# Weight-block sums of the paired shared MLP moved from VectorE to GpSimd

A Trainium2 kernel in raw Bass, reviewed for correctness before it was run.

## The reference

~~~python
import numpy as np
import jax
import jax.numpy as jnp
def _softmax(x, axis=-1):
    return jax.nn.softmax(x, axis=axis)
def _gelu(x):
    return jax.nn.gelu(x, approximate=True)
def _silu(x):
    return jax.nn.silu(x)
def _sigmoid(x):
    return jax.nn.sigmoid(x)
def _layernorm(x, axis=-1, eps=1e-05):
    m = jnp.mean(x, axis=axis, keepdims=True)
    v = jnp.var(x, axis=axis, keepdims=True)
    return (x - m) / jnp.sqrt(v + eps)
def _scatter_add(tgt, idx, src, axis=0):
    return tgt.at[idx].add(src)
def _segment_sum(src, seg, n):
    return jax.ops.segment_sum(src, seg, n)
kernel_name = 'mk_cond_resid_d4_seqx_r4_a94a6c'
def setup_inputs(seed: int=0):
    np.random.seed(seed)
    _w = jnp.asarray
    def _rec_inputs():
        import jax
        import jax.numpy as jnp
        _rk = jax.random.key(seed)
        x = 7.22e-05 + 1 * jax.random.normal(jax.random.fold_in(_rk, 1), (4, 512, 256), jnp.float32)
        _lenS = 512 - jax.random.randint(jax.random.fold_in(_rk, 7), (4,), 0, max(1, 512 // 4) + 1, jnp.int32)
        _lenS2 = 512 - jax.random.randint(jax.random.fold_in(_rk, 8), (4,), 0, max(1, 512 // 4) + 1, jnp.int32)
        cond_8 = -0.104238 + 1.01173 * jax.random.normal(jax.random.fold_in(_rk, 11), (4, 8), jnp.float32)
        return (x, cond_8)
    x, cond_8 = _rec_inputs()
    def _L0_cond_setup():
        import jax, jax.numpy as jnp
        import numpy as np
        TOP_K = 2
        NUM_MOE_LAYERS = 12
        def _gemma_mlp(x, gate_w, up_w, down_w):
            g = jnp.einsum('bsh,hi->bsi', x, gate_w)
            u = jnp.einsum('bsh,hi->bsi', x, up_w)
            return jnp.einsum('bsi,ih->bsh', jax.nn.gelu(g, approximate=True) * u, down_w)
        key = jax.random.key(seed)
        ks = jax.random.split(key, 8)
        B, S, H, I, E = (32, 64, 256, 1024, 8)
        std = 0.02
        return {'x': jax.random.normal(ks[0], (B, S, H), jnp.float32), 'router_logits': jax.random.normal(ks[1], (B, E), jnp.float32), 'skill_gate': jax.random.normal(ks[2], (E, H, I), jnp.float32) * std, 'skill_up': jax.random.normal(ks[3], (E, H, I), jnp.float32) * std, 'skill_down': jax.random.normal(ks[4], (E, I, H), jnp.float32) * std, 'shared_gate': jax.random.normal(ks[5], (H, I), jnp.float32) * std, 'shared_up': jax.random.normal(ks[6], (H, I), jnp.float32) * std, 'shared_down': jax.random.normal(ks[7], (I, H), jnp.float32) * std}
    _L0_cond_all = _L0_cond_setup()
    _L0_cond_in = {k: v for k, v in _L0_cond_all.items() if k in ('skill_gate', 'skill_up', 'skill_down', 'shared_gate', 'shared_up', 'shared_down')}
    del _L0_cond_all
    def _L1_cond_setup():
        import jax, jax.numpy as jnp
        import numpy as np
        B, S, D = (16, 512, 256)
        E, H = (8, 512)
        key = jax.random.key(seed)
        ks = jax.random.split(key, 8)
        scale = 0.02
        x = jax.random.normal(ks[0], (B, S, D), dtype=jnp.float32)
        opcode_onehot = jax.random.uniform(ks[1], (B, E), dtype=jnp.float32)
        W_up = jax.random.normal(ks[2], (E, H, D), dtype=jnp.float32) * scale
        b_up = jnp.zeros((E, H), dtype=jnp.float32)
        W_gate = jax.random.normal(ks[3], (E, H, D), dtype=jnp.float32) * scale
        b_gate = jnp.zeros((E, H), dtype=jnp.float32)
        W_down = jax.random.normal(ks[4], (E, D, H), dtype=jnp.float32) * scale
        b_down = jnp.zeros((E, D), dtype=jnp.float32)
        return {'x': x, 'opcode_onehot': opcode_onehot, 'W_up': W_up, 'b_up': b_up, 'W_gate': W_gate, 'b_gate': b_gate, 'W_down': W_down, 'b_down': b_down}
    _L1_cond_all = _L1_cond_setup()
    _L1_cond_in = {k: v for k, v in _L1_cond_all.items() if k in ('W_up', 'b_up', 'W_gate', 'b_gate', 'W_down', 'b_down')}
    del _L1_cond_all
    def _L2_cond_setup():
        import jax, jax.numpy as jnp
        import numpy as np
        key = jax.random.key(seed)
        k1, k2, k3, k4, k5 = jax.random.split(key, 5)
        B, N, T, O, G = (32, 64, 256, 256, 8)
        x = jax.random.normal(k1, (B, N, T), dtype=jnp.float32)
        y = jax.random.uniform(k2, (B, G), dtype=jnp.float32)
        weight = jax.random.normal(k3, (G, O, T), dtype=jnp.float32) * (1.0 / np.sqrt(T))
        mask = jax.random.uniform(k4, (O, T), dtype=jnp.float32)
        bias = jax.random.normal(k5, (O,), dtype=jnp.float32)
        return {'x': x, 'y': y, 'weight': weight, 'mask': mask, 'bias': bias}
    _L2_cond_all = _L2_cond_setup()
    _L2_cond_in = {k: v for k, v in _L2_cond_all.items() if k in ('weight', 'mask', 'bias')}
    del _L2_cond_all
    def _L3_cond_setup():
        import jax, jax.numpy as jnp
        import numpy as np
        R = 16
        ALPHA = 32.0
        SCALING = ALPHA / R
        key = jax.random.key(seed)
        ks = jax.random.split(key, 6)
        B, T, C, O, E = (16, 375, 256, 256, 8)
        x = jax.random.normal(ks[0], (B, T, C), dtype=jnp.float32)
        w = jax.random.uniform(ks[1], (B, E), dtype=jnp.float32)
        W_base = jax.random.normal(ks[2], (O, C), dtype=jnp.float32) * 0.02
        b_base = jax.random.normal(ks[3], (O,), dtype=jnp.float32) * 0.02
        As = jax.random.normal(ks[4], (E, R, C), dtype=jnp.float32) * 0.02
        Bs = jax.random.normal(ks[5], (E, O, R), dtype=jnp.float32) * 0.02
        return {'x': x, 'w': w, 'W_base': W_base, 'b_base': b_base, 'As': As, 'Bs': Bs}
    _L3_cond_all = _L3_cond_setup()
    _L3_cond_in = {k: v for k, v in _L3_cond_all.items() if k in ('W_base', 'b_base', 'As', 'Bs')}
    del _L3_cond_all
    return {'x': x, 'cond_8': cond_8, 'L0_cond_skill_gate': _L0_cond_in['skill_gate'], 'L0_cond_skill_up': _L0_cond_in['skill_up'], 'L0_cond_skill_down': _L0_cond_in['skill_down'], 'L0_cond_shared_gate': _L0_cond_in['shared_gate'], 'L0_cond_shared_up': _L0_cond_in['shared_up'], 'L0_cond_shared_down': _L0_cond_in['shared_down'], 'L1_cond_W_up': _L1_cond_in['W_up'], 'L1_cond_b_up': _L1_cond_in['b_up'], 'L1_cond_W_gate': _L1_cond_in['W_gate'], 'L1_cond_b_gate': _L1_cond_in['b_gate'], 'L1_cond_W_down': _L1_cond_in['W_down'], 'L1_cond_b_down': _L1_cond_in['b_down'], 'L2_cond_weight': _L2_cond_in['weight'], 'L2_cond_mask': _L2_cond_in['mask'], 'L2_cond_bias': _L2_cond_in['bias'], 'L3_cond_W_base': _L3_cond_in['W_base'], 'L3_cond_b_base': _L3_cond_in['b_base'], 'L3_cond_As': _L3_cond_in['As'], 'L3_cond_Bs': _L3_cond_in['Bs']}
def reference(x, cond_8, L0_cond_skill_gate, L0_cond_skill_up, L0_cond_skill_down, L0_cond_shared_gate, L0_cond_shared_up, L0_cond_shared_down, L1_cond_W_up, L1_cond_b_up, L1_cond_W_gate, L1_cond_b_gate, L1_cond_W_down, L1_cond_b_down, L2_cond_weight, L2_cond_mask, L2_cond_bias, L3_cond_W_base, L3_cond_b_base, L3_cond_As, L3_cond_Bs):
    import jax
    import jax.numpy as jnp
    def _L0_cond_ref(x, router_logits, skill_gate, skill_up, skill_down, shared_gate, shared_up, shared_down):
        import jax, jax.numpy as jnp
        import numpy as np
        TOP_K = 2
        NUM_MOE_LAYERS = 12
        def _gemma_mlp(x, gate_w, up_w, down_w):
            g = jnp.einsum('bsh,hi->bsi', x, gate_w)
            u = jnp.einsum('bsh,hi->bsi', x, up_w)
            return jnp.einsum('bsi,ih->bsh', jax.nn.gelu(g, approximate=True) * u, down_w)
        B = x.shape[0]
        E = skill_gate.shape[0]
        rw = jax.nn.softmax(router_logits.astype(jnp.float32), axis=-1)
        w, sel = jax.lax.top_k(rw, TOP_K)
        w = w / w.sum(axis=-1, keepdims=True)
        w = w.astype(x.dtype)
        scale = 1.0 / NUM_MOE_LAYERS
        w = scale * w + (1.0 - scale) * jax.lax.stop_gradient(w)
        dense_w = jnp.zeros((B, E), x.dtype).at[jnp.arange(B)[:, None], sel].add(w)
        def step(acc, params):
            g, u, d, we = params
            return (acc + we[:, None, None] * _gemma_mlp(x, g, u, d), None)
        out, _ = jax.lax.scan(step, jnp.zeros_like(x), (skill_gate, skill_up, skill_down, dense_w.T))
        out = out + _gemma_mlp(x, shared_gate, shared_up, shared_down)
        return out
    def _L1_cond_ref(x, opcode_onehot, W_up, b_up, W_gate, b_gate, W_down, b_down):
        import jax, jax.numpy as jnp
        import numpy as np
        B, S, D = (16, 512, 256)
        E, H = (8, 512)
        expert = jnp.argmax(opcode_onehot, axis=-1)
        wu, bu = (W_up[expert], b_up[expert])
        wg, bg = (W_gate[expert], b_gate[expert])
        wd, bd = (W_down[expert], b_down[expert])
        up = jnp.einsum('bsd,bhd->bsh', x, wu) + bu[:, None, :]
        gate = jnp.einsum('bsd,bhd->bsh', x, wg) + bg[:, None, :]
        hidden = jax.nn.silu(up) * gate
        out = jnp.einsum('bsh,bdh->bsd', hidden, wd) + bd[:, None, :]
        return out
    def _L2_cond_ref(x, y, weight, mask, bias):
        import jax, jax.numpy as jnp
        import numpy as np
        masked_w = weight * mask[None, :, :]
        w_bot = jnp.einsum('bg,got->bot', y, masked_w)
        return jnp.einsum('bnt,bot->bno', x, w_bot) + bias
    def _L3_cond_ref(x, w, W_base, b_base, As, Bs):
        import jax, jax.numpy as jnp
        import numpy as np
        R = 16
        ALPHA = 32.0
        SCALING = ALPHA / R
        out = jnp.einsum('btc,oc->bto', x, W_base) + b_base
        h = jnp.einsum('btc,erc->bter', x, As)
        lora = jnp.einsum('bter,eor,be->bto', h, Bs, w)
        return out + lora * SCALING
    x = x + _L0_cond_ref(x, cond_8, L0_cond_skill_gate, L0_cond_skill_up, L0_cond_skill_down, L0_cond_shared_gate, L0_cond_shared_up, L0_cond_shared_down)
    x = x + _L1_cond_ref(x, cond_8, L1_cond_W_up, L1_cond_b_up, L1_cond_W_gate, L1_cond_b_gate, L1_cond_W_down, L1_cond_b_down)
    x = x + _L2_cond_ref(x, cond_8, L2_cond_weight, L2_cond_mask, L2_cond_bias)
    x = x + _L3_cond_ref(x, cond_8, L3_cond_W_base, L3_cond_b_base, L3_cond_As, L3_cond_Bs)
    return x
_drawn_inputs = setup_inputs
def setup_inputs(seed=0):
    import zlib
    import numpy as np
    out = dict(_drawn_inputs(seed))
    spreads = {'L1_cond_b_up': (0.0, 0.8), 'L1_cond_b_gate': (0.0, 0.8), 'L1_cond_b_down': (0.0, 0.1)}
    factors = {'L3_cond_b_base': 6.989}
    for name, (base, spread) in spreads.items():
        noise = np.random.default_rng([zlib.crc32(name.encode()), seed]).standard_normal(out[name].shape)
        drawn = base * np.exp(spread * noise) if base else spread * noise
        out[name] = jnp.asarray(drawn.astype(out[name].dtype))
    for name, factor in factors.items():
        out[name] = (out[name] * factor).astype(out[name].dtype)
    return out
~~~

## The kernel before

This version passed the check below.

Parts that the change does not touch are left out, as marked.

~~~python
import numpy as np
import concourse.bass as bass
from concourse import mybir
from contextlib import ExitStack
F32 = mybir.dt.float32
F32R = mybir.dt.float32r
I32 = mybir.dt.int32
U32 = mybir.dt.uint32
ALU = mybir.AluOpType
ACT = mybir.ActivationFunctionType
AX = mybir.AxisListType
P = 128
B, S, D = 4, 512, 256
E = 8
I0 = 1024
H1 = 512
R = 16
KD = D // P
NQ = S // P
MLP_CHUNKS = I0 // P
CH = 3 * MLP_CHUNKS
C1 = H1 // P
PIECES = CH // 2
RAW_SLOTS = 3
W_SLOTS = 4
KIND = 2 * 3
SCALE = 1.0 / 12
LORA_SCALE = 32.0 / R
PICK = 5 + E
HALF = S // 2
PREP_AT = {3: "route", 8: "bias"}
PREPS = ["x"] + [PREP_AT[i] for i in sorted(PREP_AT)]
X_TURN_AT = {4: 1, 7: 2, 9: 3}
X_HI_AT = {5: 1, 8: 2, 10: 3}
X_LO_AT = {6: 1, 9: 2, 12: 3}
# ... lines 36 to 40 left out
OUT_AT = 8
C_AT = 11
CA_AT = CH - 1
XSUM_AT = 14
TURN_AT = 15
SPLIT_AHEAD = 2
WARM = 6
C_PLACE = {2: 1, 3: 3}
OUT_PLACE = 7
X1_PLACE = 2
XSUM_PLACE = 8
PAIR_TURN = {1: 0, 2: 1, 4: 2, 6: 3}
PAIR_TURN_AT = {2: 0, 3: 1, 5: 2, 7: 3}
REST_TURN = {9: 0, 11: 1, 13: 2, 14: 3}
REST_LO_AT = {10: 0, 12: 1, 14: 2, 15: 3}
# ... lines 56 to 61 left out
PAIR = 2
SKILL = 2 * MLP_CHUNKS
L1_PLACE = {1: 5, 2: 5, 3: 4}
X2_PLACE = {2: 6, 3: 5}
HIDDENS = [0, CH, 2 * CH + C1, 2 * CH + C1 + SKILL + C1, 2 * CH + C1 + 2 * (SKILL + C1)]
PAIR_FROM = HIDDENS[PAIR] + MLP_CHUNKS + C1
PAIR_TO = HIDDENS[PAIR + 1]
PRODUCTS, COPIES, SUMS, PARTS = 7, 3, 4, 3
# ... lines 70 to 86 left out
ROUTE_STEPS = 13
A_STEPS = E + 3
# ... lines 89 to 102 left out
PAIR_PIECES = [("skill", 0), ("skill", 2), ("skill", 4), ("pair", 0), ("skill", 6), ("skill", 8), ("pair", 2), ("skill", 10),
               ("pair", 4), ("skill", 12), ("pair", 6), ("skill", 14)] + [("skill", SKILL + c) for c in range(0, SKILL, 2)]
def pair_raw_slot(j):
    return (j + 2) % RAW_SLOTS
def pair_raw_uses(j):
    return raw_uses(1, (9, 10, 11)[j % RAW_SLOTS]) + j // RAW_SLOTS + 1
def piece_of(kind, c):
    return PAIR_PIECES.index((kind, c - c % 2))
def build(nc, t):
    ctx = ExitStack()
    with ctx:
        def sb(name, shape, dt=F32):
            return ctx.enter_context(nc.sbuf_tensor(name, shape, dt))
        def sem(name):
            return ctx.enter_context(nc.semaphore(name))
# ... lines 118 to 199 left out
        bias_dram = nc.dram_tensor("bias_rows", (B, D), F32, kind="Internal").ap()
        bank_a = [ctx.enter_context(nc.psum_tensor(f"bank_a{n}", [P, S], F32)) for n in range(2)]
        bank_b = [ctx.enter_context(nc.psum_tensor(f"bank_b{n}", [P, S], F32)) for n in range(2)]
        out0 = ctx.enter_context(nc.psum_tensor("out0", [P, KD, S], F32))
        tail = ctx.enter_context(nc.psum_tensor("tail", [P, KD, S], F32))
# ... lines 205 to 305 left out
        def combined(x, n):
            return x[:, n % 2, (n // 2) * S:(n // 2 + 1) * S]
        def wait(eng, semaphore, value):
            if not (isinstance(value, int) and value <= 0):
                eng.wait_ge(semaphore, value)
        def batch_cols(b):
            return bass.ds(b * S, S)
        PHASE = [(res_hi, res_lo, n) for n in range(2)] + [(w_hi, w_lo, n) for n in range(2, W_SLOTS)]
        AFTER_PAIR = [(res_hi, res_lo, 0), (w_hi, w_lo, 0), (w_hi, w_lo, 2), (w_hi, w_lo, 3), (w_hi, w_lo, 1), (res_hi, res_lo, 1)]
# ... lines 315 to 324 left out
        def _(sp):
            def load_piece(p, after, gate, up, down):
                s, c = raw_slot(p), (2 * p) % MLP_CHUNKS
                if after is not None:
                    sp.wait_ge(split_lo, after)
                cols = slice(c * P, (c + 2) * P)
                for n, w in ((0, gate), (2, up)):
                    sp.dma_start(raw[:, s, n:n + 2, :],
                                 w.rearrange("(k p) i -> p k i", p=P)[:, :, cols]).then_inc(raw_in[s], 16)
                for c2 in range(2):
                    sp.dma_start(raw[:, s, 4:6, c2 * P:(c2 + 1) * P],
                                 down[(c + c2) * P:(c + c2 + 1) * P, :]
                                 .rearrange("p (j d) -> p j d", j=KD)).then_inc(raw_in[s], 16)
            shared = [t["L0_cond_shared_" + n] for n in ("gate", "up", "down")]
            skill = [t["L0_cond_skill_" + n] for n in ("gate", "up", "down")]
# ... lines 340 to 353 left out
            def load_x(b):
                blocks = t["x"][b].rearrange("(n j) (k q i) -> q j k n i", j=32, q=4, i=32)
                for q in range(4):
                    sp.dma_start(early[32 * q:32 * (q + 1), b * NQ * D:(b + 1) * NQ * D]
                                 .rearrange("j (k n i) -> j k n i", k=KD, i=32), blocks[q]).then_inc(x_in[b], 16)
            for k in range(KD):
                cols = slice(k * P, (k + 1) * P)
                sp.dma_start(x_nat[:, 0, :, cols], x_rows[0][:, :, cols]).then_inc(x0_in[k], 16)
            for c in range(2):
                cols = slice(c * P, (c + 1) * P)
# ... lines 364 to 371 left out
            load_x(1)
            sp.wait_ge(chosen_ready, 1)
            expert_pieces(0, 0, {1: lambda: load_x(2), 2: lambda: load_x(3)})
            free = ((l3_turn, 2),
                    (tail_free, PREPS.index("bias") + 1),
                    (l3_lo, 1))
            def load_first_l1(n):
                sp.wait_ge(*free[n])
                load_l1(sp.value_load(chosen[0:1, 2:3], min_val=0, max_val=E - 1), *l1_weights[n])
            expert_pieces(0, 1, {0: lambda: load_first_l1(0), 1: lambda: load_first_l1(1), 2: lambda: load_first_l1(2)})
            for p in range(1, 4):
                last = max(q for q in range(1, PIECES) if raw_slot(q) == raw_slot(p))
                load_piece(p, splits_done(0, 2 * last + 1), *shared)
            sp.wait_ge(turn_f, 3 * C1)
            e = sp.value_load(chosen[0:1, 5:6], min_val=0, max_val=E - 1)
            for raw1, name in l1_weights:
                load_l1(e, raw1, name)
            expert_pieces(1, 0)
            expert_pieces(1, 1)
            def later_l1(b):
                sp.wait_ge(turn_f, 3 * C1 * b)
                e = sp.value_load(chosen[0:1, 3 * b + 2:3 * b + 3], min_val=0, max_val=E - 1)
                for raw1, name in l1_weights:
                    load_l1(e, raw1, name)
            def later_piece(j, gate, up, down):
                slot, (kind, c) = pair_raw_slot(j), PAIR_PIECES[j]
                if j < RAW_SLOTS:
                    sp.wait_ge(split_lo, splits_done(1, 2 * (9 + j) + 1))
                elif PAIR_PIECES[j - RAW_SLOTS][0] == "skill":
                    sp.wait_ge(split_lo, splits_done(PAIR, PAIR_PIECES[j - RAW_SLOTS][1] + 1))
                else:
                    sp.wait_ge(pair_w_lo, PARTS * (PAIR_PIECES[j - RAW_SLOTS][1] + 1) + 2)
                m = c % MLP_CHUNKS
                cols = slice(m * P, (m + 2) * P)
                for n, w in ((0, gate), (2, up)):
                    sp.dma_start(raw[:, slot, n:n + 2, :],
                                 w.rearrange("(k p) i -> p k i", p=P)[:, :, cols]).then_inc(raw_in[slot], 16)
                for c2 in range(2):
                    sp.dma_start(raw[:, slot, 4:6, c2 * P:(c2 + 1) * P],
                                 down[(m + c2) * P:(m + c2 + 1) * P, :]
                                 .rearrange("p (j d) -> p j d", j=KD)).then_inc(raw_in[slot], 16)
            def later_skill(b, n):
                e = sp.value_load(chosen[0:1, 3 * b + n:3 * b + n + 1], min_val=0, max_val=E - 1)
                return [w[bass.ds(e, 1)].rearrange("a r c -> (a r) c") for w in skill]
            for j, (kind, c) in enumerate(PAIR_PIECES):
                if kind == "skill" and c % MLP_CHUNKS == 0:
                    rows = later_skill(PAIR + c // SKILL, c % SKILL // MLP_CHUNKS)
                later_piece(j, *(rows if kind == "skill" else shared))
                if j == 4:
                    later_l1(PAIR)
                if j == 13:
                    later_l1(PAIR + 1)
            for h in range(2):
                sp.wait_ge(out_ready, 2 * (B - 1) + 1 + 2 * h)
                sp.dma_start(t["out"][B - 1].rearrange("(q p) d -> p q d", q=NQ)[:, 2 * h:2 * h + 2],
                             out_sb[:, 2 * h:2 * h + 2, :]).then_inc(last_stored, 16)
            sp.wait_ge(last_stored, 32)
        @block.gpsimd
        def _(pool):
            pool.dma_start(logits[:, :], t["cond_8"]).then_inc(cond_in, 16)
            nc.gpsimd.memset(ident[:, :], 0.0).then_inc(const_pool, 1)
            pool.wait_ge(const_pool, 1)
            nc.gpsimd.affine_select(out=ident[:, :], in_=ident[:, :], compare_op=ALU.not_equal, fill=1.0, base=0,
                                    pattern=[[-1, P]], channel_multiplier=1).then_inc(const_pool, 1)
            pool.wait_ge(split_lo, 2)
            base_blocks = t["L3_cond_W_base"].rearrange("(n j) (k q i) -> q j k n i", j=32, q=4, i=32)
            b3_blocks = t["L3_cond_Bs"].rearrange("(q e) (n j) r -> q e j n r", q=4, j=32)
# ... lines 439 to 445 left out
            for e in range(E):
                pool.dma_start(y_rows[e * R:(e + 1) * R, :],
                               t["cond_8"][:, e:e + 1].rearrange("b e -> e b").broadcast_to([R, B]),
                               allow_slow_non_contiguous=True).then_inc(y_in, 16)
            pool.dma_start(a3, t["L3_cond_As"].rearrange("e r c -> (e r) c")).then_inc(l3_in, 16)
            row = lambda name: t[name].rearrange("(a n) -> a n", a=1)
            pool.dma_start(bias3_b[:, :], row("L3_cond_b_base").broadcast_to([B, D])).then_inc(rows_moved, 16)
            pool.dma_start(bias2_rows, row("L2_cond_bias").broadcast_to([P, D])).then_inc(l3_in, 16)
            pool.dma_start(bias2[:, :], t["L2_cond_bias"].rearrange("(k p) -> p k", p=P),
                           allow_slow_non_contiguous=True).then_inc(l3_in, 16)
            pool.dma_start(mask_nat[:, :].rearrange("p (k d) -> p k d", k=KD),
                           t["L2_cond_mask"].rearrange("(k p) d -> p k d", p=P)).then_inc(w2_in, 16)
            pool.wait_ge(tail_ready, PREPS.index("x") + 1)
            pool.wait_ge(x_turn, B - 1)
            for k in range(KD):
                pool.dma_start(w2_raw[:, :, k * D:(k + 1) * D],
                               t["L2_cond_weight"][:, k * P:(k + 1) * P, :].rearrange("g p d -> p g d")).then_inc(w2_in, 16)
            def load_biases(b):
                e = pool.value_load(chosen[0:1, bass.ds(b * 3 + 2, 1)], min_val=0, max_val=E - 1)
                for n, name in enumerate(("b_up", "b_gate", "b_down")):
                    width = KD if n == 2 else C1
                    pool.dma_start(bias1_raw[:, n * C1:n * C1 + width], t["L1_cond_" + name][bass.ds(e, 1)]
                                   .rearrange("a (c p) -> p (a c)", p=P), allow_slow_non_contiguous=True)\
                        .then_inc(bias1_in, 16)
            def store(b):
                pool.wait_ge(out_ready, 2 * (b + 1))
                pool.dma_start(t["out"][bass.ds(b, 1)].rearrange("a (q p) d -> p (a q) d", q=NQ),
                               out_sb[:, :, :]).then_inc(rows_moved, 16)
            pool.wait_ge(chosen_ready, 1)
            load_biases(0)
            pool.wait_ge(bias_row_ready, 1)
            pool.dma_start(bias_dram, bias_row[:, :]).then_inc(bias_rows_out, 16)
            pool.wait_ge(bias_rows_out, 16)
            pool.dma_start(bias_all[:, :, :].rearrange("p b d -> p (b d)"),
                           bias_dram.rearrange("(a b) d -> a (b d)", a=1).broadcast_to([P, B * D])).then_inc(bias_rows_in, 16)
            for b in range(1, B):
                store(b - 1)
                pool.wait_ge(bias1_staged, b)
                load_biases(b)
            pool.wait_ge(rows_moved, 16 * B)
        @block.scalar
        def _(act):
            def split(b, i):
                if b >= PAIR:
                    return later_split(b, i)
                p = i // 2
                act.wait_ge(raw_in[raw_slot(p)], 64 * raw_uses(b, p))
                if i - W_SLOTS >= 2:
                    wait(act, down_done, hiddens_before(b) + hidden_of(b, i - W_SLOTS) + 1)
                elif not first(b):
                    last = max(c for c in range(CH) if c >= 2 and (c - i) % W_SLOTS == 0)
                    act.wait_ge(down_done, hiddens_before(b) - CH + last + 1)
                nc.scalar.activation(split_slots(i)[0], raw[:, raw_slot(p), :, (i % 2) * P:(i % 2 + 1) * P],
                                     ACT.Copy).then_inc(split_hi, 1)
            def later_split(b, i):
                c = i + (b - PAIR) * SKILL
                j = piece_of("skill", c)
                act.wait_ge(raw_in[pair_raw_slot(j)], 64 * pair_raw_uses(j))
                if c in (2, 3):
                    act.wait_ge(down_done, hiddens_before(1) + hidden_of(1, 18 + c) + 1)
                elif 4 <= c < MLP_CHUNKS + 2:
                    act.wait_ge(down_done, hiddens_before(PAIR) + hidden_of(PAIR, c - 4) + 1)
                elif MLP_CHUNKS + 2 <= c <= SKILL:
                    act.wait_ge(down_done, hiddens_before(PAIR) + hidden_of(PAIR, c - 2) + 1)
                elif c == SKILL + 1:
                    act.wait_ge(pair_product, PRODUCTS * (MLP_CHUNKS - 1))
                elif c in (SKILL + 2, SKILL + 3):
                    act.wait_ge(pair_product, PRODUCTS * MLP_CHUNKS)
                    act.wait_ge(pair_down, 2 * (MLP_CHUNKS - 2))
                elif c == SKILL + 4:
                    act.wait_ge(pair_down, 2 * MLP_CHUNKS)
                elif c == SKILL + 5:
# ... lines 518 to 522 left out
            def activate(b, n, func, bias=None):
                g = hiddens_before(b) + n
                act.wait_ge(a_ready, g + 1)
                wait(act, hid_lo_ready, same_tile_before(g) + 1)
                if g == PAIR_TO + 1:
                    act.wait_ge(pair_hid, 2 * MLP_CHUNKS)
                kw = {} if bias is None else {"bias": bias}
                nc.scalar.activation(hid[:, tile_of(g)], bank_a[tile_of(g)][:, :], func, **kw).then_inc(act_ready, 1)
            def hidden_hi(b, n):
                g = hiddens_before(b) + n
                act.wait_ge(hid_ready, g + 1)
                wait(act, down_done, same_tile_before(g) + 1)
                if g == PAIR_TO + 1:
                    act.wait_ge(pair_down, 2 * MLP_CHUNKS)
# ... lines 537 to 558 left out
            def beside_l1(c):
# ... lines 560 to 563 left out
                if c == 3:
                    pair_main_hi(0)
            def pair_raw(m):
                j = piece_of("pair", m)
                return raw[:, pair_raw_slot(j), :, (m % 2) * P:(m % 2 + 1) * P], raw_in[pair_raw_slot(j)], 64 * pair_raw_uses(j)
            def pair_main_hi(m):
                blocks, landed, count = pair_raw(m)
                act.wait_ge(landed, count)
                if m == 0:
                    act.wait_ge(down_done, hiddens_before(PAIR))
                elif m == 1:
                    act.wait_ge(down_done, PAIR_FROM)
                else:
                    act.wait_ge(pair_product, PRODUCTS * (m - 1))
                nc.scalar.activation(w_hi_blocks[:, main_blocks(m)], blocks[:, 0:4], ACT.Copy).then_inc(pair_w_hi, 1)
                wait(act, pair_down, 2 * (m - 2))
                nc.scalar.activation(w_hi_blocks[:, down_blocks(m)], blocks[:, 4:6], ACT.Copy).then_inc(pair_w_hi, 1)
            def pair_sums_hi(m):
                act.wait_ge(pair_w_sum, SUMS * (m + 1))
                nc.scalar.activation(w_hi_blocks[:, sum_blocks(m)], sums[:, :, :], ACT.Copy).then_inc(pair_w_hi, 1)
            def pair_hidden_hi(m, n):
                act.wait_ge(pair_hid, 2 * m + n + 1)
                wait(act, pair_down, 2 * m - n)
                if m == 0 and n == 0:
                    act.wait_ge(tail_ready, tails_before(PAIR) + product_of(PAIR, "out"))
                full, hi, _ = pair_tiles[n]
                nc.scalar.activation(hi, full, ACT.Copy).then_inc(pair_hid_hi, 1)
            def pair_unit(m):
# ... lines 592 to 610 left out
                act.wait_ge(pair_product, PRODUCTS * m + 3)
                wait(act, pair_hid_lo, 2 * m)
                if m == 0:
                    act.wait_ge(xs_lo_ready, 4 * PAIR)
# ... lines 615 to 625 left out
                act.wait_ge(pair_product, PRODUCTS * m + 6)
                wait(act, pair_hid_lo, 2 * m - 1)
                nc.scalar.activation(act_o[:, :], bank_x[:, :], ACT.Gelu_apprx_tanh).then_inc(pair_gelu, 1)
                hidden_hi(PAIR, n)
# ... lines 630 to 735 left out
            act.wait_ge(second_in, 32)
            nc.scalar.activation(res_hi[:, 1, 0:4], raw[:, raw_slot(0), 0:4, P:2 * P], ACT.Copy).then_inc(second_hi, 1)
            act.wait_ge(route_step, 3)
            nc.scalar.activation(expo[:, :], logits[:, :], ACT.Exp, bias=neg_max[:, :],
# ... lines 740 to 750 left out
        def _(dve):
# ... lines 752 to 808 left out
            def a2_step_n(b, n):
                wait(dve, a2_step, b * A_STEPS + n)
                if n == 0:
                    dve.wait_ge(w2_in, 48)
# ... lines 813 to 838 left out
            def x_sum(b):
                for k in range(KD):
                    cols = batch_cols(b)
                    nc.vector.tensor_tensor(xs[:, k], x_lo[:, k, cols].bitcast(F32), x_hi[:, k, cols].bitcast(F32),
                                            ALU.add).then_inc(xsum_ready, 1)
            def x1(b):
                dve.wait_ge(down_done, hiddens_before(b))
# ... lines 846 to 848 left out
                for k in range(KD):
                    nc.vector.tensor_tensor(xs[:, k], sums_of(b - 1)[:, k, :], xs[:, k], ALU.add).then_inc(xs_ready, 1)
                residual_lo(b, 0)
            def x2(b, n_last):
                dve.wait_ge(down_done, hiddens_before(b) + n_last + 1)
                for k in range(KD):
                    nc.vector.scalar_tensor_tensor(xs[:, k], spare_of(b)[:, k, :], bias1[:, 2 * C1 + k:2 * C1 + k + 1],
                                                   xs[:, k], ALU.add, ALU.add).then_inc(xs_ready, 1)
                residual_lo(b, 1)
            def output_rows(b, q, tiles, sums):
                row = bias_all[:, bass.ds(b - 1, 1)].broadcast_to([P, tiles, D])
                nc.vector.tensor_tensor(out_sb[:, q:q + tiles], sums.rearrange("p (q d) -> p q d", q=tiles), row,
                                        ALU.add).then_inc(out_ready, 1)
            def output(b):
                dve.wait_ge(bias_rows_in, 16)
# ... lines 864 to 869 left out
            def end_sum(stage, h, k, products, out):
                if stage == 0:
                    return nc.vector.tensor_tensor(out, half(products, k, h), half(xs, k, h), ALU.add)
                return nc.vector.scalar_tensor_tensor(out, half(products, k, h), bias1[:, 2 * C1 + k:2 * C1 + k + 1],
                                                      half(xs, k, h), ALU.add, ALU.add)
            def end_highs(stage, products, done):
                for k in range(KD):
                    dve.wait_ge(*done[k])
                    end_sum(stage, 0, k, products, half(xs_hi, k, 0)).then_inc(end_hi, 1)
            def end_floats(stage, h, products, done=None):
                for k in range(KD):
                    if done:
                        dve.wait_ge(*done[k])
                    end_sum(stage, h, k, products, half(xs, k, h)).then_inc(end_f, 1)
            def end_lows(stage, h):
# ... lines 885 to 892 left out
            def last_tail():
# ... lines 894 to 896 left out
                for m in range(2 * C1):
# ... lines 898 to 900 left out
                    nc.vector.scalar_tensor_tensor(hid[slot], bank_b[half_bank(m)][:, 0:HALF], bias1[:, C1 + c:C1 + c + 1],
                                                   hid[slot], ALU.add, ALU.mult).then_inc(hid_ready, 1)
                    if m in meanwhile:
                        meanwhile[m]()
# ... lines 905 to 1058 left out
            def beside_l1(c):
                if c == 0:
                    dve.wait_ge(rows_moved, 16 * PAIR)
                    nc.vector.tensor_tensor(out_pair, x_lo[:, :, 2 * S:3 * S].bitcast(F32), x_hi[:, :, 2 * S:3 * S].bitcast(F32),
                                            ALU.add).then_inc(t_step, 1)
                    for k, place in enumerate((c3[:, :], sums_flat)):
                        nc.vector.tensor_tensor(place, x_lo[:, k, 3 * S:].bitcast(F32), x_hi[:, k, 3 * S:].bitcast(F32),
                                                ALU.add).then_inc(t_step, 1)
                elif c == 1:
                    dve.wait_ge(t_step, 3)
                    nc.vector.tensor_tensor(t_tiles[0], out_pair[:, 0], c3[:, :], ALU.subtract).then_inc(t_step, 1)
                    nc.vector.tensor_tensor(t_tiles[2], sums_flat, c3[:, :], ALU.subtract).then_inc(t_step, 1)
                elif c == 2:
                    dve.wait_ge(t_step, 5)
                    nc.vector.scalar_tensor_tensor(t_tiles[1], t_tiles[0], -1.0, sums_flat, ALU.mult, ALU.subtract)\
                        .then_inc(t_step, 1)
                    dve.wait_ge(t_step, 6)
                    nc.vector.scalar_tensor_tensor(t_tiles[3], t_tiles[1], -1.0, out_pair[:, 1], ALU.mult, ALU.subtract)\
                        .then_inc(t_step, 1)
                    combined_lo((0, 2), 0)
                else:
                    combined_lo((1, 3), 2)
                    pair_main_lo(0)
            def combined_lo(which, before):
                for n in which:
                    before += 1
                    dve.wait_ge(t_hi, before)
                    nc.vector.tensor_tensor(combined(x_lo, n), t_tiles[n], combined(x_hi, n).bitcast(F32), ALU.subtract)\
                        .then_inc(t_lo, 1)
            def pair_raw(m):
                j = piece_of("pair", m)
                return raw[:, pair_raw_slot(j), :, (m % 2) * P:(m % 2 + 1) * P], raw_in[pair_raw_slot(j)], 64 * pair_raw_uses(j)
            def pair_sums(m):
                blocks, landed, count = pair_raw(m)
                done = SUMS * m
                dve.wait_ge(landed, count)
                wait(dve, pair_w_lo, PARTS * m)
                nc.vector.tensor_tensor(sums[:, 0], blocks[:, 2], blocks[:, 3], ALU.add).then_inc(pair_w_sum, 1)
                nc.vector.tensor_tensor(sums[:, 2], blocks[:, 0], blocks[:, 2], ALU.add).then_inc(pair_w_sum, 1)
                dve.wait_ge(pair_w_sum, done + 1)
                nc.vector.tensor_tensor(sums[:, 1], sums[:, 0], blocks[:, 0], ALU.add).then_inc(pair_w_sum, 1)
                dve.wait_ge(pair_w_sum, done + 3)
                nc.vector.tensor_tensor(sums[:, 3], sums[:, 1], blocks[:, 1], ALU.add).then_inc(pair_w_sum, 1)
            def pair_main_lo(m):
                blocks, _, _ = pair_raw(m)
                for n, (part, place) in enumerate(((blocks[:, 0:4], main_blocks(m)), (blocks[:, 4:6], down_blocks(m)))):
                    dve.wait_ge(pair_w_hi, PARTS * m + n + 1)
                    nc.vector.tensor_tensor(w_lo_blocks[:, place], part, w_hi_blocks[:, place].bitcast(F32), ALU.subtract)\
                        .then_inc(pair_w_lo, 1)
            def pair_sums_lo(m):
                dve.wait_ge(pair_w_hi, PARTS * (m + 1))
                nc.vector.tensor_tensor(w_lo_blocks[:, sum_blocks(m)], sums[:, :, :], w_hi_blocks[:, sum_blocks(m)].bitcast(F32),
                                        ALU.subtract).then_inc(pair_w_lo, 1)
            def pair_hidden_lo(m, n):
                dve.wait_ge(pair_hid_hi, 2 * m + n + 1)
                full, hi, lo = pair_tiles[n]
                nc.vector.tensor_tensor(lo, full, hi.bitcast(F32), ALU.subtract).then_inc(pair_hid_lo, 1)
            def pair_unit(m):
                n = hidden_of(PAIR, MLP_CHUNKS + m)
                dve.wait_ge(pair_product, PRODUCTS * m + 2)
                dve.wait_ge(pair_copy, COPIES * m + 1)
                nc.vector.tensor_tensor(first_copy, bank_y[:, :], first_copy, ALU.add).then_inc(pair_sum, 1)
                if m:
                    pair_hidden_lo(m - 1, 0)
                    pair_hidden_lo(m - 1, 1)
                if m + 1 < MLP_CHUNKS:
                    pair_sums(m + 1)
                    pair_main_lo(m + 1)
                else:
                    split(PAIR + 1, 0)
                if m == 1:
                    weights_split_lo(PAIR, 3, ca_hi, ca_lo, tail[:, 1, :])
                dve.wait_ge(pair_product, PRODUCTS * m + 5)
                dve.wait_ge(pair_copy, COPIES * m + 3)
                nc.vector.tensor_tensor(high_sum, bank_x[:, :], high_sum, ALU.add).then_inc(pair_sum, 1)
                if m + 1 < MLP_CHUNKS:
                    pair_sums_lo(m + 1)
                    split(PAIR, MLP_CHUNKS + m + 1)
                else:
                    split(PAIR + 1, 1)
                if m == 0:
                    weights_split_lo(PAIR, 2, a2_hi, a2_lo, a2[:, :])
                    output(PAIR)
                if m in PAIR_TURN_AT:
                    turn_chunk_lo(PAIR, PAIR_TURN_AT[m])
                if m in PAIR_TURN:
                    turn_chunk(PAIR, PAIR_TURN[m])
                hidden(PAIR, n, weight=mine[:, 1:2])
                dve.wait_ge(pair_product, PRODUCTS * m + 7)
                dve.wait_ge(pair_copy, COPIES * m + 2)
                nc.vector.tensor_tensor(low_sum, bank_y[:, :], low_sum, ALU.add).then_inc(pair_sum, 1)
                dve.wait_ge(pair_gelu, 2 * m + 2)
                dve.wait_ge(pair_sum, 3 * m + 2)
                nc.vector.scalar_tensor_tensor(act_o[:, :], high_sum, -1.0, act_o[:, :], ALU.mult, ALU.mult).then_inc(pair_hid, 1)
                dve.wait_ge(pair_sum, 3 * m + 3)
                nc.vector.scalar_tensor_tensor(low_sum, low_sum, -1.0, first_copy, ALU.mult, ALU.mult).then_inc(pair_hid, 1)
                hidden_lo(PAIR, n)
            def pair_head():
                b = PAIR
                for i in range(MLP_CHUNKS):
                    n = hidden_of(b, i)
                    if i == 0:
                        stage_mine(b)
                        dve.wait_ge(mine_staged, b + 1)
                    hidden(b, n, weight=mine[:, 0:1])
                    if i + SPLIT_AHEAD <= MLP_CHUNKS:
                        split(b, i + SPLIT_AHEAD)
                    hidden_lo(b, n)
                    if i == 0:
                        x1(b)
                        weights_split_lo(b - 1, 3, ca_hi, ca_lo, tail[:, 1, :])
                        stage_bias1(b)
                    if i == C_PLACE[b] + 1:
                        c3_sum(b)
                    if 1 <= i <= L1_PLACE[b]:
                        a2_step_n(b, 2 * i - 2)
                        a2_step_n(b, 2 * i - 1)
                    if i == C_PLACE[b] + 2:
                        weights_split_lo(b, 1, c3_hi, c3_lo, c3[:, :])
                    if i == L1_PLACE[b]:
                        l1_chunks(b, n + 1)
                    if i == X2_PLACE[b]:
                        x2(b, hidden_of(b, L1_PLACE[b]) + C1)
                        pair_sums(0)
                    if i == MLP_CHUNKS - 1:
                        pair_sums_lo(0)
            def pair_rest():
                b = PAIR + 1
                for i in range(SKILL):
                    n = hidden_of(b, i)
                    if i == 0:
                        pair_hidden_lo(MLP_CHUNKS - 1, 0)
                        pair_hidden_lo(MLP_CHUNKS - 1, 1)
                        stage_mine(b)
                        stage_bias1(b)
                        dve.wait_ge(mine_staged, b + 1)
                    w = i // MLP_CHUNKS
                    hidden(b, n, weight=mine[:, w:w + 1])
                    if i + SPLIT_AHEAD < SKILL:
                        split(b, i + SPLIT_AHEAD)
                    hidden_lo(b, n)
                    if i == 0:
                        x_sum(PAIR)
                    if i == X1_PLACE:
                        x1(b)
                    if i == C_PLACE[b]:
                        a2_step_n(b, 0)
                    if i == C_PLACE[b] + 1:
                        c3_sum(b)
                        a2_step_n(b, 1)
                    if i == L1_PLACE[b]:
# ... lines 1210 to 1266 left out
        def _(pe):
            def product(out, w_hi_, w_lo_, v_hi, v_lo, start, stop):
                nc.tensor.matmul(out, w_hi_, v_hi, start=start, stop=False)
                nc.tensor.matmul(out, w_hi_, v_lo, start=False, stop=False)
                return nc.tensor.matmul(out, w_lo_, v_hi, start=False, stop=stop)
            def gate_up(b, pair, weights, v_hi, v_lo):
                wait_pair_free(b, pair)
                for half in range(2):
                    gate_or_up(b, pair, half, weights, v_hi, v_lo)
            def gate_or_up(b, pair, half, weights, v_hi, v_lo):
                (hi, lo), n = weights, 2 * half
                bank = (bank_a, bank_b)[half][tile_of(hiddens_before(b) + pair)]
# ... lines 1279 to 1281 left out
            def down(b, n, weights, banks, start, stop):
# ... lines 1283 to 1291 left out
                ins.then_inc(down_done, 1)
            def wait_pair_free(b, pair):
                if pair >= 2 or not first(b):
                    pe.wait_ge(hid_ready, same_tile_before(hiddens_before(b) + pair) + 1)
            def first_gate_up():
                (hi, lo), cols = split_slots(0), slice(0, S)
                banks = ((bank_a[0][:, :], 0), (bank_b[0][:, :], 2))
                for k in range(KD):
# ... lines 1300 to 1307 left out
                    for (bank, n), done in zip(banks, (a_ready, b_ready)):
                        ins = nc.tensor.matmul(bank, hi[:, n + k], x_lo[:, k, cols], start=False, stop=k == KD - 1)
                        if k == KD - 1:
                            ins.then_inc(done, 1)
            def l0_gate_up(b, i):
                if first(b) and i == 0:
# ... lines 1314 to 1328 left out
            def last_down_banks():
# ... lines 1330 to 1332 left out
                for j, done in ((0, bank0_done), (1, down_done)):
                    product(tail[:, j, :], hi[:, 4 + j], lo[:, 4 + j], hid_hi[:, tile], hid_lo[:, tile], False, True)\
                        .then_inc(done, 1)
            def l1_gate_up(b, c, pair):
                if c == 0:
                    pe.wait_ge(turn_lo, C1 * b)
# ... lines 1339 to 1381 left out
            def last_tail():
# ... lines 1383 to 1398 left out
                def gate_up_half(m):
# ... lines 1400 to 1402 left out
                    for bank, n, done, left in ((bank_a, 0, a_ready, act_ready), (bank_b, 2, b_ready, hid_ready)):
                        pe.wait_ge(left, hiddens_before(B) + m - 1)
                        for k in range(KD):
                            ins = product(bank[half_bank(m)][:, 0:HALF], w1_hi[:, c, n + k], w1_lo[:, c, n + k],
                                          xs_hi[:, k, cols], xs_lo[:, k, cols], k == 0, k == KD - 1)
                        ins.then_inc(done, 1)
                def down_half(m):
                    h, c = m // C1, m % C1
# ... lines 1411 to 1448 left out
            def prep(what):
                use = PREPS.index(what)
                wait(pe, tail_free, use)
                one = lambda out, lhs, rhs: nc.tensor.matmul(out, lhs, rhs, start=True, stop=True)
                if what == "x":
# ... lines 1454 to 1517 left out
            def pair_unit(m):
# ... lines 1519 to 1521 left out
                x_k = (lambda k: x_hi[:, k, batch_cols(PAIR)], lambda k: x_lo[:, k, batch_cols(PAIR)])
                pe.wait_ge(pair_w_lo, PARTS * m + 1)
                if m:
                    pe.wait_ge(pair_gelu, 2 * m)
                else:
                    pe.wait_ge(hid_ready, PAIR_FROM - 1)
                pair_product_of(m, 0)
                wait(pe, pair_sum, 3 * m)
                pair_product_of(m, 1)
                l0_down(PAIR, i - 1)
# ... lines 1532 to 1535 left out
                pe.wait_ge(pair_copy, COPIES * m + 1)
                pe.wait_ge(pair_w_lo, PARTS * (m + 1))
                pair_product_of(m, 2)
                pe.wait_ge(split_lo, splits_done(PAIR, i))
# ... lines 1540 to 1619 left out
INPUTS = ["x", "cond_8", "L0_cond_skill_gate", "L0_cond_skill_up", "L0_cond_skill_down", "L0_cond_shared_gate",
# ... lines 1621 to 1623 left out
def kernel(**inputs):
# ... lines 1625 to 1630 left out
    for name in INPUTS:
        a = np.ascontiguousarray(inputs[name])
        arrays[f"in_{name}"] = a
        tensors[name] = nc.dram_tensor(f"in_{name}", a.shape, mybir.dt.from_np(a.dtype), kind="ExternalInput").ap()
    tensors["out"] = nc.dram_tensor("out_x4", (B, S, D), mybir.dt.float32, kind="ExternalOutput").ap()
# ... lines 1636 to 1639 left out
~~~

## The change

The change takes `pair_sums`, the four fp32 block additions that prepare each chunk of the paired shared MLP, off VectorE and runs them on GpSimd, so that VectorE has less to do in `pair_head` and `pair_unit`. GpSimd does chunks 0 and 1 after loading the biases of batch 1, and chunks 2 to 7 after loading those of batch 2. The handshakes through `pair_w_sum`, `pair_w_lo` and `raw_in` stay as they were. SP gains a wait on `pair_w_sum`, so that a raw slot is not refilled before GpSimd has read it.

~~~diff
--- before.py
+++ after.py
@@ -400,8 +400,9 @@
                 elif PAIR_PIECES[j - RAW_SLOTS][0] == "skill":
                     sp.wait_ge(split_lo, splits_done(PAIR, PAIR_PIECES[j - RAW_SLOTS][1] + 1))
                 else:
                     sp.wait_ge(pair_w_lo, PARTS * (PAIR_PIECES[j - RAW_SLOTS][1] + 1) + 2)
+                    sp.wait_ge(pair_w_sum, SUMS * (PAIR_PIECES[j - RAW_SLOTS][1] + 2))
                 m = c % MLP_CHUNKS
                 cols = slice(m * P, (m + 2) * P)
                 for n, w in ((0, gate), (2, up)):
                     sp.dma_start(raw[:, slot, n:n + 2, :],
@@ -477,12 +478,32 @@
             pool.dma_start(bias_dram, bias_row[:, :]).then_inc(bias_rows_out, 16)
             pool.wait_ge(bias_rows_out, 16)
             pool.dma_start(bias_all[:, :, :].rearrange("p b d -> p (b d)"),
                            bias_dram.rearrange("(a b) d -> a (b d)", a=1).broadcast_to([P, B * D])).then_inc(bias_rows_in, 16)
+            def pair_raw(m):
+                j = piece_of("pair", m)
+                return raw[:, pair_raw_slot(j), :, (m % 2) * P:(m % 2 + 1) * P], raw_in[pair_raw_slot(j)], 64 * pair_raw_uses(j)
+            def pair_sums(m):
+                blocks, landed, count = pair_raw(m)
+                done = SUMS * m
+                pool.wait_ge(landed, count)
+                wait(pool, pair_w_lo, PARTS * m)
+                nc.gpsimd.tensor_tensor(sums[:, 0], blocks[:, 2], blocks[:, 3], ALU.add).then_inc(pair_w_sum, 1)
+                nc.gpsimd.tensor_tensor(sums[:, 2], blocks[:, 0], blocks[:, 2], ALU.add).then_inc(pair_w_sum, 1)
+                pool.wait_ge(pair_w_sum, done + 1)
+                nc.gpsimd.tensor_tensor(sums[:, 1], sums[:, 0], blocks[:, 0], ALU.add).then_inc(pair_w_sum, 1)
+                pool.wait_ge(pair_w_sum, done + 3)
+                nc.gpsimd.tensor_tensor(sums[:, 3], sums[:, 1], blocks[:, 1], ALU.add).then_inc(pair_w_sum, 1)
             for b in range(1, B):
                 store(b - 1)
                 pool.wait_ge(bias1_staged, b)
                 load_biases(b)
+                if b < PAIR:
+                    pair_sums(0)
+                    pair_sums(1)
+                elif b == PAIR:
+                    for m in range(2, MLP_CHUNKS):
+                        pair_sums(m)
             pool.wait_ge(rows_moved, 16 * B)
         @block.scalar
         def _(act):
             def split(b, i):
@@ -1087,19 +1108,8 @@
                         .then_inc(t_lo, 1)
             def pair_raw(m):
                 j = piece_of("pair", m)
                 return raw[:, pair_raw_slot(j), :, (m % 2) * P:(m % 2 + 1) * P], raw_in[pair_raw_slot(j)], 64 * pair_raw_uses(j)
-            def pair_sums(m):
-                blocks, landed, count = pair_raw(m)
-                done = SUMS * m
-                dve.wait_ge(landed, count)
-                wait(dve, pair_w_lo, PARTS * m)
-                nc.vector.tensor_tensor(sums[:, 0], blocks[:, 2], blocks[:, 3], ALU.add).then_inc(pair_w_sum, 1)
-                nc.vector.tensor_tensor(sums[:, 2], blocks[:, 0], blocks[:, 2], ALU.add).then_inc(pair_w_sum, 1)
-                dve.wait_ge(pair_w_sum, done + 1)
-                nc.vector.tensor_tensor(sums[:, 1], sums[:, 0], blocks[:, 0], ALU.add).then_inc(pair_w_sum, 1)
-                dve.wait_ge(pair_w_sum, done + 3)
-                nc.vector.tensor_tensor(sums[:, 3], sums[:, 1], blocks[:, 1], ALU.add).then_inc(pair_w_sum, 1)
             def pair_main_lo(m):
                 blocks, _, _ = pair_raw(m)
                 for n, (part, place) in enumerate(((blocks[:, 0:4], main_blocks(m)), (blocks[:, 4:6], down_blocks(m)))):
                     dve.wait_ge(pair_w_hi, PARTS * m + n + 1)
@@ -1121,9 +1131,8 @@
                 if m:
                     pair_hidden_lo(m - 1, 0)
                     pair_hidden_lo(m - 1, 1)
                 if m + 1 < MLP_CHUNKS:
-                    pair_sums(m + 1)
                     pair_main_lo(m + 1)
                 else:
                     split(PAIR + 1, 0)
                 if m == 1:
@@ -1178,9 +1187,8 @@
                     if i == L1_PLACE[b]:
                         l1_chunks(b, n + 1)
                     if i == X2_PLACE[b]:
                         x2(b, hidden_of(b, L1_PLACE[b]) + C1)
-                        pair_sums(0)
                     if i == MLP_CHUNKS - 1:
                         pair_sums_lo(0)
             def pair_rest():
                 b = PAIR + 1
~~~

## The check

The check is the build for the chip, then a run in the instruction-level simulator with its race detector on. The run must end, and the outputs must be finite and agree with the reference within bounds. The ways it can end:

A. it passes
B. a data race: two accesses to the same memory (SBUF, PSUM or DRAM) that nothing orders, a PSUM bank conflict among them
C. a semaphore race: a wait that different increments can meet, or an increment or clear that is not ordered with a wait and can change what the wait sees
D. deadlock or hang: instructions wait on each other for ever, whether the build finds the cycle, the simulator stops, or the run times out
E. NaN or inf turns up in an output or on the way
F. wrong values: finite, but they differ from the reference by more than the check allows
G. a read of memory that was never written or still holds another tile's data, or an access out of bounds
H. the build refuses the kernel: no space, an operand or instruction that the hardware rules do not allow, or a check of the builder such as low-precision accumulation
I. the chip stops the program with an error

## The review, before the run

**`sums`, first use (least trusted).** VectorE also uses this tile as scratch. In `beside_l1`, c == 0 writes `x_lo[:, 1, 3*S:] + x_hi[:, 1, 3*S:]` into `sums_flat`. At c == 1 it is read into `t_tiles[2]`, and at c == 2 into `t_tiles[1]`. The definition is among the lines left out. The name and size agree with a flat view of `sums`: four 128-column blocks make 512 columns, which is S.

`beside_l1` belongs to the L1 part of batch 2's stage. ACT's c == 3 calls `pair_main_hi(0)`, which waits `down_done` for `hiddens_before(PAIR)` = 52. `L1_PLACE[2]` is 5, so this L1 part starts after hidden 5 of `pair_head`.

The old `pair_sums(0)` ran on VectorE at `X2_PLACE[2]` = 6. Program order, with VectorE's own waits in between, put it behind every scratch use.

On GpSimd, `pair_sums(0)` runs in trip b = 1. The gates before it are:
- `out_ready` >= 2, the output of batch 0.
- `bias1_staged` >= 1, reached in stage 1.
- `raw_in` for piece j = 3 in slot 2.
- `wait(pool, pair_w_lo, 0)`, which emits nothing.

SP loads piece 3 after `split_lo` reaches `splits_done(PAIR, 1)`. `pair_head` starts its own splits at `split(b, 0 + SPLIT_AHEAD)`, which is split 2, so split 1 precedes it. The piece can therefore land near the start of stage 2, while `beside_l1` c == 0 is still several hiddens away. None of the gates names `t_step`.

The other direction is open too. `beside_l1` c == 0 waits only `rows_moved` >= 32, which is the `bias3_b` load plus `store(0)`. GpSimd issues both before `pair_sums(0)`. The later waits in `beside_l1` are on `t_step` and, through `combined_lo` and `pair_main_lo`, on `t_hi` and `pair_w_hi`. VectorE never waits on `pair_w_sum`.

So GpSimd's writes of `sums[:, 0..3]` and VectorE's write and reads of `sums_flat` are unordered. In the likely timing VectorE overwrites finished sums. `pair_sums_hi(0)` would then accept `pair_w_sum` >= 4 and split x data as weights. What is missing is a GpSimd wait before chunk 0, for `t_step` >= 6 at the least.

**`sums`, later chunks.** `pair_sums(m)` waits `pair_w_lo` >= 3m. VectorE's order is two main parts, then `pair_sums_lo`, so count 3m is `pair_sums_lo(m-1)`. That follows ACT's `pair_sums_hi(m-1)` through `pair_w_hi`. Safe.

**Inside one `pair_sums`.** `sums[:, 1]` waits `done + 1` and `sums[:, 3]` waits `done + 3`, so both dependent additions wait on their producer. The Trainium skill's GPSIMD Engine Reference asks for a semaphore only when another core wrote the partitions. These additions stay in their own partitions and wait anyway. All operands are fp32 in SBUF.

**Raw slots.** Pieces j = 6, 9, 11 and 13 replace pair pieces 0, 2, 4 and 6. The new wait `SUMS * (c + 2)` gives 8, 16, 24 and 32, which is the end of the second chunk in each piece. `pair_main_lo` no longer follows a VectorE wait for landing, but its `pair_w_hi` wait follows ACT's. Safe.

**Deadlock.** `load_biases(1)` is issued before chunks 0 and 1, so `stage_bias1(2)` in `pair_head` can proceed. Chunk 1 needs `pair_sums_lo(0)` at i = 7, which needs only chunk 0. `store(1)` then waits `out_ready` >= 4, from `output(PAIR)` in `pair_unit(0)`. That point needs `pair_sums_lo(1)`, so chunk 1, which GpSimd has already passed. Chunks 2 to 7 precede `store(2)`, whose output comes after the pair units. `load_biases(2)` precedes `pair_rest`. No cycle found.

**Semaphores.** `pair_w_sum` has one incrementing engine, in order, 4 × 8 = 32 in all. No ambiguous wait.

**Numerics.** The same additions run in the same order, so values change only through the overwritten scratch.

Chances: A 5%, B 85%, C 1%, D 4%, E 0.5%, F 3%, G 0.5%, H 0.5%, I 0.5%.

Forecast: B.

## The result

The version failed with a data race.

~~~text
RaceCondition: Single-core race (core 0)
WRITE(sums) without proper synchronization with prior op READ(sums) which is Pool instruction #47, but this WRITE is only synchronized with Pool instructions through #8.
Prior Instruction I-1008 :  PL TensorTensor wait:S[pair_w_sum]>=1 out=[dt.float32@sums_set+128:[[512, 128], [1, 128]]] in=[dt.float32@sums_set:[[512, 128], [1, 128]], dt.float32@raw_set+3072:[[4608, 128], [1, 128]]] op=AluOpType.add  update:S[pair_w_sum]++1
Current Instruction I-2952 : DVE TensorTensor out=[dt.float32@sums_set:[[512, 128], [1, 512]]] in=[dt.float32@x_lo_set+3584:[[4096, 128], [1, 512]], dt.float32@x_hi_set+3584:[[4096, 128], [1, 512]]] op=AluOpType.add  update:S[t_step]++1
~~~

## The repair

A later version passed the same check. Against the failing version:

~~~diff
--- before.py
+++ after.py
@@ -492,18 +492,19 @@
                 pool.wait_ge(pair_w_sum, done + 1)
                 nc.gpsimd.tensor_tensor(sums[:, 1], sums[:, 0], blocks[:, 0], ALU.add).then_inc(pair_w_sum, 1)
                 pool.wait_ge(pair_w_sum, done + 3)
                 nc.gpsimd.tensor_tensor(sums[:, 3], sums[:, 1], blocks[:, 1], ALU.add).then_inc(pair_w_sum, 1)
             for b in range(1, B):
                 store(b - 1)
                 pool.wait_ge(bias1_staged, b)
                 load_biases(b)
                 if b < PAIR:
+                    pool.wait_ge(t_lo, 4)
                     pair_sums(0)
                     pair_sums(1)
                 elif b == PAIR:
                     for m in range(2, MLP_CHUNKS):
                         pair_sums(m)
             pool.wait_ge(rows_moved, 16 * B)
         @block.scalar
         def _(act):
             def split(b, i):
~~~

## Why

The tile `sums` has two uses, and the change separated them without an edge between them. VectorE uses it first as scratch: in `beside_l1`, c == 0 writes `sums_flat`, c == 1 reads it into `t_tiles[2]`, and c == 2 reads it into `t_tiles[1]`. After that it holds the four block sums of a chunk.

Before the change, both uses were on VectorE. `pair_sums(0)` stood in `pair_head` at `if i == X2_PLACE[b]:`, which is i = 6. `l1_chunks`, where `beside_l1` belongs by its name (the call is left out), stands at `L1_PLACE[b]`, which is i = 5. VectorE's program order, with its own waits in between, kept scratch and sums apart, so no printed wait on another engine said it.

The change moved `pair_sums(0)` to GpSimd, in the trip b = 1. What stands ahead of it there is `store(0)`, `pool.wait_ge(bias1_staged, b)`, `load_biases(1)`, and the wait for the raw piece. `wait(pool, pair_w_lo, PARTS * m)` emits nothing for m = 0. None of these follows the scratch use. On the other side, c == 0 waits only `dve.wait_ge(rows_moved, 16 * PAIR)`, and nothing printed in `beside_l1` waits for `pair_w_sum`.

The message can be decoded.

- **Prior instruction, on Pool.** It waits `S[pair_w_sum]>=1`. Of the two printed forms `done + 1` and `done + 3`, this is `done + 1` with done = 0, so m = 0. It writes `sums` at offset 128 from `sums` at 0 and `raw` at 3072, which is `sums[:, 1] = sums[:, 0] + blocks[:, 0]`. `raw` has 4608 elements per partition over 3 slots, 1536 each, so 3072 is slot 2. The first pair piece is j = 3, and `pair_raw_slot(3)` = (3 + 2) % 3 = 2.
- **Current instruction, on VectorE.** It writes all 512 columns of `sums` from `x_lo` and `x_hi` at 3584. With 4096 elements per partition and KD = 2, k = 1 starts at 2048, and 3 * S adds 1536, giving 3584. This is the second trip of the loop in c == 0, whose place is `sums_flat`. So `sums_flat` is the same memory as `sums`.

The tool lists the GpSimd addition as the earlier access. The scratch write therefore came after at least part of chunk 0's sums, the reverse of the intended order. VectorE was synchronized with Pool only through #8, while the reader is #47.

**The repair.** One line, `pool.wait_ge(t_lo, 4)`, goes ahead of `pair_sums(0)`. `combined_lo` increments `t_lo` once per tile: `(0, 2)` at c == 2 gives two, and `(1, 3)` at c == 3 gives the other two. The fourth follows every printed scratch access of `sums_flat`, all of them earlier on VectorE. GpSimd thus cannot touch chunk 0 until the scratch is dead.

This cures the fault, because it restores the order that VectorE's program gave, and the run passed. It also closes no cycle: c == 3 reaches `combined_lo` before `pair_main_lo(0)`, and the first need for `pair_sums_lo(0)` is at i = 7. Chunks 1 to 7 follow chunk 0 on GpSimd.

The added `sp.wait_ge(pair_w_sum, ...)` of the failing version guards raw slots and has nothing to do with this race; the repair leaves it alone.

The evidence does not settle which Pool instruction is #8, what the outputs would have been, or whether the earlier `t_step` >= 6 would be enough (not run).

## On a chip

It could do harm on a chip as well: GpSimd and VectorE would write and read the same SBUF bytes with no semaphore between them, so the shared MLP's chunk 0 sums, or the combined x tiles made from the scratch, could be silently wrong. That the engines run independently and that unsynchronised access is a real hazard is what the Trainium skill's page "Trainium Architecture — The Big Picture" states; the wrong values themselves were not run.

## The review in hindsight

The forecast of B was right, and so was the place. The deciding step was to look for every other use of the moved function's output tile, which turned up `sums_flat` in `beside_l1`, and then to list what orders the two: "None of the gates names `t_step`", and in the other direction "VectorE never waits on `pair_w_sum`".

The definition of `sums_flat` was not visible, and the review said so and argued from the size, 4 × 128 = 512 columns. The tool's message confirms it, with `sums_set` written over 512 columns. The predicted timing, scratch written after finished sums, agrees with the order in which the tool lists the two accesses, though the message shows only one of the four additions as earlier.

The proposed edge, a GpSimd wait for `t_step` >= 6, differs from the one that was run, `t_lo` >= 4, which is later and covers it. The finding that chunk 1 onward, the raw slots and the deadlock order were safe agrees with the passing repair, which keeps those handshakes and adds one wait ahead of chunk 0.

## What to carry to other kernels

When work moves from one engine to another, list every buffer it touches and every other user of that buffer, views under other names included, because program order and waits on the old engine may have been the only thing that ordered them. A counting wait that becomes `>= 0` for the first trip orders nothing (here the helper `wait` leaves it out), so check the first trip's entry against whatever used the buffer before. Guarding the inputs, as the added raw-slot wait did here, does not guard the output tile.
